# A change to a kernel

A Trainium2 kernel in raw Bass. Each change is traced through the code before it is run; then its result is given, and at the end why.

## The inputs

From the reference program:

~~~python
kernel_name = 'mk_conv_seq_d2_conv_nchw64_9b43a4'
_drawn_inputs = setup_inputs
def setup_inputs(seed: int = 0):
    np.random.seed(seed)
    _w = jnp.asarray
    def _rec_inputs():
        import jax
        import jax.numpy as jnp
        _gk = jax.random.key(seed)
        x = -0.0005207 + 1.001 * jax.random.normal(jax.random.fold_in(_gk, 1), (8, 64, 64, 64), jnp.float32)
        return x
    x = _rec_inputs()
    def _L0_conv_setup():
        import jax, jax.numpy as jnp
        import numpy as np
        INTER = 32
        def conv1x1(x, w, b):
            return jnp.einsum('bchw,oc->bohw', x, w) + b[None, :, None, None]
        key = jax.random.key(seed)
        ks = jax.random.split(key, 12)
        B, C, H, W = (8, 64, 64, 64)
        inter = INTER
        s_in = 1.0 / np.sqrt(C)
        s_int = 1.0 / np.sqrt(inter)
        return {'x': jax.random.normal(ks[0], (B, C, H, W), jnp.float32), 'g_w': jax.random.normal(ks[1], (inter, C), jnp.float32) * s_in, 'g_b': jax.random.normal(ks[2], (inter,), jnp.float32) * s_in, 'theta_w': jax.random.normal(ks[3], (inter, C), jnp.float32) * s_in, 'theta_b': jax.random.normal(ks[4], (inter,), jnp.float32) * s_in, 'phi_w': jax.random.normal(ks[5], (inter, C), jnp.float32) * s_in, 'phi_b': jax.random.normal(ks[6], (inter,), jnp.float32) * s_in, 'W_w': jax.random.normal(ks[7], (C, inter), jnp.float32) * s_int, 'W_b': jax.random.normal(ks[8], (C,), jnp.float32) * s_int, 'Wz1_w': jax.random.normal(ks[9], (C, inter), jnp.float32) * s_int, 'Wz1_b': jax.random.normal(ks[10], (C,), jnp.float32) * s_int, 'mb': jax.random.normal(ks[11], (inter, 256), jnp.float32)}
    _L0_conv_all = _L0_conv_setup()
    _L0_conv_in = {k: v for k, v in _L0_conv_all.items() if k in ('g_w', 'g_b', 'theta_w', 'theta_b', 'phi_w', 'phi_b', 'W_w', 'W_b', 'Wz1_w', 'Wz1_b', 'mb', )}
    del _L0_conv_all
    def _L1_conv_setup():
        import jax, jax.numpy as jnp
        import numpy as np
        key = jax.random.key(seed)
        k1, k2 = jax.random.split(key)
        B, C, H, W = (8, 64, 64, 64)
        x = jax.random.normal(k1, (B, C, H, W), dtype=jnp.float32)
        stdv = 1.0 / np.sqrt(C)
        weight = jax.random.uniform(k2, (C, C), dtype=jnp.float32, minval=-stdv, maxval=stdv)
        return {'x': x, 'weight': weight}
    _L1_conv_all = _L1_conv_setup()
    _L1_conv_in = {k: v for k, v in _L1_conv_all.items() if k in ('weight', )}
    del _L1_conv_all
    return {
        "x": x,
        "L0_conv_g_w": _L0_conv_in["g_w"],
        "L0_conv_g_b": _L0_conv_in["g_b"],
        "L0_conv_theta_w": _L0_conv_in["theta_w"],
        "L0_conv_theta_b": _L0_conv_in["theta_b"],
        "L0_conv_phi_w": _L0_conv_in["phi_w"],
        "L0_conv_phi_b": _L0_conv_in["phi_b"],
        "L0_conv_W_w": _L0_conv_in["W_w"],
        "L0_conv_W_b": _L0_conv_in["W_b"],
        "L0_conv_Wz1_w": _L0_conv_in["Wz1_w"],
        "L0_conv_Wz1_b": _L0_conv_in["Wz1_b"],
        "L0_conv_mb": _L0_conv_in["mb"],
        "L1_conv_weight": _L1_conv_in["weight"],
    }
def setup_inputs(seed=0):
    import zlib
    import numpy as np
    out = dict(_drawn_inputs(seed))
    spreads = {}
    factors = {'L0_conv_phi_b': 2.844}
    for name, (base, spread) in spreads.items():
        noise = np.random.default_rng([zlib.crc32(name.encode()), seed]).standard_normal(out[name].shape)
        drawn = base * np.exp(spread * noise) if base else spread * noise
        out[name] = jnp.asarray(drawn.astype(out[name].dtype))
    for name, factor in factors.items():
        out[name] = (out[name] * factor).astype(out[name].dtype)
    return out
~~~

## The kernel

This version passes the check below. Parts that the changes do not touch are left out, as marked.

~~~python
from contextlib import ExitStack
import concourse.bass as bass
from concourse import mybir
ALU = mybir.AluOpType
ACT = mybir.ActivationFunctionType
AX_X = mybir.AxisListType.X
F32 = mybir.dt.float32
F16 = mybir.dt.float16
BF16 = mybir.dt.bfloat16
U32 = mybir.dt.uint32
RMAX = bass.bass_isa.ReduceOp.max
P = 128
GROUP = 512
# ... lines 14 to 17 left out
def non_local_then_graph(nc, x, weights_in, wstat_in, bstat_in, out_w_in, out_b_in, g_bias_in,
                         bank_in, bank_t_in, ident_in, out):
    B, C, N = x.shape
    I = C // 2
    NG = N // GROUP
    NK = N // GROUP
    NC = N // P
    PER = GROUP // P
    BANK = bank_in.shape[1]
    BC = BANK // P
    S0 = 3 * I
    R0 = S0 + 2
    R1 = C + 2
    MAIN = [2 * I + 1, C + 1]
    BANKW = I + 1
    ACC = [PER * (MAIN[0] + BANKW), PER * MAIN[1]]
# ... lines 34 to 39 stand in the diff
        return b * NG + g
    def tile0(b, layer, g):
        return group_no(b, g) * T[layer]
    def splits0(who, b, layer, g):
        return group_no(b, g) * SPLITS[layer][who]
# ... lines 45 to 51 left out
    with ExitStack() as ctx:
        def sb(name, shape, dt):
            return ctx.enter_context(nc.sbuf_tensor(name, shape, dt))
        def psum(name, shape, dt):
            return ctx.enter_context(nc.psum_tensor(name, shape, dt))
        def sem(name):
            return ctx.enter_context(nc.semaphore(name))
        def sem_pair(name):
            return [sem(f"{name}_{layer}") for layer in range(2)]
# ... lines 61 to 68 left out
        b_out = sb("b_out", [P, 1], F32)
        g_bias = sb("g_bias", [P, PER * I], F32)
        bank = sb("bank", [P, BANK], F32)
        bank_t = sb("bank_t", [P, BC, I], F32)
        bank_val = sb("bank_val", [P, BC, 2 * I + 1], F16)
# ... lines 74 to 76 left out
        zero16 = sb("zero16", [32, GROUP], F16)
        x_sb = sb("x_sb", [P, N], F32)
        x16 = sb("x16", [P, N], F16)
        full32 = sb("full32", [S0, 2, GROUP], F32)
        q0 = sb("q0", [P, N], F16)
# ... lines 82 to 87 stand in the diff
        x1_full = sb("x1_full", [P, GROUP], F32)
        q1a = sb("q1a", [P, N], F16)
        k1a = sb("k1a", [P, N], F16)
        q1b = sb("q1b", [P, N], F16)
        k1b = sb("k1b", [P, N], F16)
        v1 = sb("v1", [P, NC, 2 * C + 1], F16)
        out_sb = sb("out_sb", [C, N], F32)
        w_exp = [sb(f"w_exp_{n}", [P, PER, GROUP], F32) for n in range(2)]
        w_rest = [sb(f"w_rest_{n}", [P, PER, GROUP], F16) for n in range(2)]
        e_bank = sb("e_bank", [P, BC, GROUP], F32)
        e_bank_rest = sb("e_bank_rest", [P, BC, GROUP], F16)
        bank_max = sb("bank_max", [C + 2, GROUP], F16)
        max_part = [sb(f"max_part_{n}", [P, PER, NK], F32) for n in range(2)]
# ... lines 101 to 103 left out
        recip = [sb(f"recip_{n}", [P, 2 * PER], F32) for n in range(2)]
        y_sum = sb("y_sum", [P, PER * I], F32)
        y_norm = [sb(f"y_norm_{n}", [P, PER, C], F32) for n in range(2)]
        y_t = sb("y_t", [C, GROUP], F32)
# ... lines 108 to 113 stand in the diff
        bound = sb("bound", [P, 6], F32)
        w_clamp = sb("w_clamp", [P, 5], F32)
        pow_up = sb("pow_up", [P, 6], F32)
# ... lines 117 to 145 stand in the diff
        scale_step = sem("scale_step")
        scale0_ready = sem("scale0_ready")
        scale1_ready = sem("scale1_ready")
        x_hi_ready = sem("x_hi_ready")
        x16_ready = sem("x16_ready")
        theta_psum_ready = sem("theta_psum_ready")
        phi_psum_ready = sem("phi_psum_ready")
        v_psum_ready = sem_pair("v_psum_ready")
        theta_ready = sem("theta_ready")
        phi_ready = sem("phi_ready")
# ... lines 156 to 158 left out
        stack0_ready = sem("stack0_ready")
        x1_hi_ready = sem("x1_hi_ready")
        x1_lo_ready = sem("x1_lo_ready")
# ... lines 162 to 176 left out
        y_seen = sem("y_seen")
        yt_psum_ready = sem_pair("yt_psum_ready")
        yt_free = sem_pair("yt_free")
        proj_psum_ready = sem("proj_psum_ready")
        x1_ready = sem("x1_ready")
# ... lines 182 to 190 left out
        exp_upper = [w_exp[n][:, :, :].bitcast(BF16) for n in range(2)]
        bank_upper = e_bank[:, :, :].bitcast(BF16)
        def upper(view, slot, first, count):
            return view[:, slot, 2 * first + 1:2 * (first + count):2]
# ... lines 195 to 224 stand in the diff
            sp.wait_ge(out_stored, (B * NG + 1) * 16)
        @block.tensor
        def _(pe):
            def row_tile(b, layer, g, kt, i):
                pe.wait_ge(row_free[layer], tile0(b, layer, g) + kt * PER + i + 1)
                queries = bass.ds(g * GROUP + i * P, P)
                keys = bass.ds(kt * GROUP, GROUP)
                if layer == 0:
                    mm = pe.matmul(row_ps[:, 0, :], q0[0:S0, queries], k0[0:S0, keys],
# ... lines 234 to 301 left out
            def turn_maxima(live, layer, g):
                images = dict(live)
                if layer == 0 and len(live) == 2:
                    pe.wait_ge(max_rows_ready[1], group_no(images[1], g) + 1)
                pe.wait_ge(max_cols_ready[layer], group_no(images[layer], g) + 1)
# ... lines 307 to 315 left out
            def clear_sums(b, layer, g):
                pe.wait_ge(acc_free[layer], group_no(b, g) + 1)
# ... lines 318 to 331 left out
            def last_steps(live, g, nxt, nxt2):
                kt = NK - 1
                for layer, b, s in last_order(live):
# ... lines 335 to 346 left out
                    elif nxt:
                        if ahead == T[layer]:
                            pe.wait_ge(max_rows_ready[layer], group_no(b, g + 1) + 1)
# ... lines 350 to 356 left out
            def turn_rows(live, layer, g):
# ... lines 358 to 361 left out
                elif layer == 0:
                    pe.wait_ge(yt_free[1], group_no(images[1], g) + 2)
                else:
                    pe.wait_ge(yt_free[0], group_no(images[0], g) + 1)
                pe.wait_ge(y_ready[layer], n + 2)
                pe.sem_inc(y_seen, 1)
# ... lines 368 to 370 left out
            def project_out(b, g):
                pe.wait_ge(yt_free[0], group_no(b, g) + 2)
                pe.wait_ge(x1_ready, group_no(b, g) + 1)
                pe.matmul(proj_ps[:, :], w_out[:, :], y_t[:, :], start=True, stop=True)\
# ... lines 375 to 381 stand in the diff
                        hooks[1][3] = lambda: turn_rows(live, 1, g - 1)
# ... lines 383 to 403 stand in the diff
                    pe.matmul(ps[:, i * w:(i + 1) * w], stack[:, tokens], w16[:, 0, c0:c1],
                              start=True, stop=False)
                    mm = pe.matmul(ps[:, i * w:(i + 1) * w], stack[:, tokens], w16[:, 1, c0:c1],
                                   start=False, stop=True)
                mm.then_inc(v_psum_ready[layer], 1)
# ... lines 409 to 412 left out
            def fill(live):
                images = dict(live)
                def tile(j, rows):
# ... lines 416 to 423 stand in the diff
                        pe.wait_ge(v_ready[1], n + 1)
                        project_values(1, j)
                    if rows:
# ... lines 427 to 439 stand in the diff
                    tile(j, True)
                if 0 in images:
                    pe.wait_ge(stack0_ready, group_no(images[0] + 1, 0) + 1)
                row_tiles(live, 0, NK - 1)
# ... lines 444 to 447 left out
                for layer, b in live:
                    pe.wait_ge(v_ready[layer], group_no(b + 1, 0) + 1)
            def passes(live):
                for layer, b in live:
                    turn_maxima(live, layer, 0)
                for layer, b in live:
                    pe.wait_ge(max_rows_ready[layer], group_no(b, 0) + 1)
# ... lines 455 to 480 left out
        def _(act):
            def exp_tile(b, layer, g, kt, c):
# ... lines 483 to 485 left out
                by = (logit[:, 0:1], scales1[:, LOGIT1])[layer]
                act.activation(w_exp[layer][:, c % PER, :], col_ps[:, layer, :], ACT.Exp,
                               scale=by).then_inc(exp_ready[layer], 1)
            def exp_bank(b, g, c):
# ... lines 490 to 492 left out
                act.activation(e_bank[:, c, :], col_ps[:, 0, :], ACT.Exp,
                               scale=logit[:, 1:2]).then_inc(exp_ready[0], 1)
            def max_rows(b, layer, g):
                act.wait_ge(max_psum_ready[layer], group_no(b, g) + 1)
                cols = bass.ds(g * GROUP, GROUP)
                if layer == 0:
                    act.activation(bank_max[C:C + 2, :], turn_ps[C:C + 2, :], ACT.Copy)
                    act.activation(q0[S0:R0, cols], turn_ps[S0:R0, :], ACT.Copy).then_inc(max_rows_ready[0], 1)
                else:
                    act.activation(q1b[C:R1, cols], turn_ps[C:R1, :], ACT.Copy).then_inc(max_rows_ready[1], 1)
            def take_sums(b, layer, g):
                act.wait_ge(exp_free[layer], tile0(b, layer, g) + T[layer] + PER)
                act.wait_ge(y_ready[layer], group_no(b, g) + 1)
                act.activation(acc_sb[layer][:, 0:ACC[layer]], acc_ps[layer][:, 0:ACC[layer]], ACT.Copy)\
                    .then_inc(acc_free[layer], 1)
            def group(live, g, nxt):
                with act.Fori(0, NK - 1) as kt:
                    for c in range(2, PER + 2):
                        for layer, b in live:
                            exp_tile(b, layer, g, kt, c)
                for layer, b, s in last_order(live):
                    tile = s + 2
                    if nxt and layer == 1 and tile == T[1] - 1:
                        max_rows(b, 1, g + 1)
                    if tile < NC:
                        exp_tile(b, layer, g, NK - 1, tile - NC + PER)
                    elif tile < T[layer]:
                        exp_bank(b, g, tile - NC)
                    elif nxt:
                        exp_tile(b, layer, g + 1, 0, tile - T[layer])
                    if nxt and layer == 0 and tile == T[0] - 1:
                        max_rows(b, 0, g + 1)
                for layer, b in live:
                    take_sums(b, layer, g)
            def passes(live):
# ... lines 528 to 531 left out
                        exp_tile(b, layer, 0, 0, tile)
                with act.Fori(0, NG - 1) as g:
                    group(live, g, True)
# ... lines 535 to 563 stand in the diff
                                act.wait_ge(stack0_ready, n + 1)
                            act.activation(full32[:, i, :], ps[0:S0, :], ACT.Identity,
                                           scale=factor[0:S0, i:i + 1], bias=b_scaled[0:S0, i:i + 1])
                            act.activation(stack[0:S0, cols], ps[0:S0, :], ACT.Identity,
                                           scale=factor[0:S0, i:i + 1], bias=b_scaled[0:S0, i:i + 1])\
                                .then_inc(done, 1)
                    if 1 in images:
# ... lines 571 to 576 stand in the diff
            round_of([(0, 0)])
            with act.Fori(0, B - 1) as b:
                round_of([(1, b), (0, b + 1)])
            round_of([(1, B - 1)])
        @block.gpsimd
        def _(pool):
            def split(b, layer, g, kt, c):
# ... lines 584 to 630 stand in the diff
            round_of([(1, B - 1)])
        @block.vector
        def _(v):
            def powers(peaks, width):
                bits = peaks.bitcast(U32)
# ... lines 636 to 645 stand in the diff
                v.tensor_copy(bound[:, 3:4], peak_all[:, :]).then_inc(scale_step, 1)
                v.wait_ge(scale_step, n + 2)
                v.scalar_tensor_tensor(bound[:, 4:5], bound[:, 2:3], stat_all[:, 4:5], out_const[:, :],
                                       ALU.mult, ALU.add).then_inc(scale_step, 1)
                v.wait_ge(scale_step, n + 3)
                v.tensor_tensor(bound[:, 4:5], bound[:, 4:5], peak_all[:, :], ALU.add).then_inc(scale_step, 1)
                v.wait_ge(scale_step, n + 4)
                v.tensor_tensor(bound[:, 5:6], bound[:, 4:5], stat_all[:, 3:4], ALU.mult).then_inc(scale_step, 1)
                v.wait_ge(scale_step, n + 5)
                v.tensor_scalar(bound[:, :], bound[:, :], TINY, None, ALU.max).then_inc(scale_step, 1)
# ... lines 656 to 661 stand in the diff
                v.tensor_scalar(sc1, pow_up[:, 4:6], 4.0, None, ALU.mult)
                v.tensor_scalar(inv1, pow_dn[:, 4:6], 0.125, None, ALU.mult).then_inc(scale_step, 1)
                v.wait_ge(scale_step, n + 8)
                v.scalar_tensor_tensor(factor[:, :], scale0[:, 0:3], inv0[:, 3:4], w_i[:, 0:3],
                                       ALU.mult, ALU.mult)
# ... lines 667 to 673 stand in the diff
                v.tensor_tensor(scales1_next[:, LOGIT1], inv1[:, 0:1], inv1[:, 0:1], ALU.mult)
                v.scalar_tensor_tensor(lift[:, 0:1], scale0[:, 0:1], LIFT, scale0[:, 1:2],
                                       ALU.mult, ALU.mult).then_inc(scale_step, 1)
                v.scalar_tensor_tensor(lift[:, 1:2], scale0[:, 1:2], LIFT / BANK_SCALE, w_s[:, 4:5],
                                       ALU.mult, ALU.mult)
                v.scalar_tensor_tensor(scales1_next[:, LIFT1], sc1[:, 0:1], LIFT, sc1[:, 0:1],
                                       ALU.mult, ALU.mult).then_inc(scale_step, 1)
                v.wait_ge(scale_step, n + 10)
# ... lines 682 to 696 stand in the diff
                chunks = bass.ds(j * PER, PER)
                dst = (v0, v1)[layer]
                lo = (I, C + 1)[layer]
                v.tensor_copy(dst[:, chunks, 0:w], here).then_inc(v_hi_ready[layer], 1)
                v.wait_ge(v_hi_ready[layer], n + 1)
                v.tensor_tensor(dst[:, chunks, lo:lo + w], here, dst[:, chunks, 0:w], ALU.subtract)\
                    .then_inc(v_ready[layer], 1)
# ... lines 704 to 707 left out
            def bank_row_max(b, g, t):
                v.wait_ge(row_ready[0], tile0(b, 0, g) + NC + t + 1)
                v.tensor_reduce(neg_max[0][:, PER + 2 * t:PER + 2 * t + 2],
                                row_ps[:, 0, :].rearrange("p (i k) -> p i k", k=BANK),
                                AX_X, ALU.max, negate=True).then_inc(row_free[0], 1)
# ... lines 713 to 730 left out
            def split_after(b, layer, g, kt, c):
# ... lines 732 to 734 left out
                v.tensor_tensor(w_rest[layer][:, c + 1, :], w_exp[layer][:, c + 1, :],
                                upper(exp_upper[layer], c + 1, 0, GROUP), ALU.subtract).then_inc(split_v[layer], 1)
# ... lines 737 to 744 left out
            def last_steps(live, g, nxt, nxt2):
                kt = NK - 1
                for layer, b, s in last_order(live):
# ... lines 748 to 756 left out
                    elif s == NC:
                        v.wait_ge(exp_ready[0], tile0(b, 0, g) + NC + 2)
                        v.tensor_tensor(e_bank_rest[:, 1, :], e_bank[:, 1, :], upper(bank_upper, 1, 0, GROUP),
                                        ALU.subtract).then_inc(split_v[0], 1)
            def normalise(b, layer, g):
# ... lines 762 to 765 left out
                by = recip[layer][:, 0:PER].unsqueeze(2)
                if layer:
                    v.reciprocal(recip[1][:, 0:PER], main[:, :, C]).then_inc(norm_step[1], 1)
# ... lines 769 to 776 left out
                v.reciprocal(recip[0][:, PER:], side[:, :, I]).then_inc(norm_step[0], 1)
                v.tensor_tensor(half, main[:, :, 0:I], main[:, :, I:2 * I], ALU.add).then_inc(norm_step[0], 1)
# ... lines 779 to 781 left out
                v.scalar_tensor_tensor(y_norm[0][:, :, I:C], side[:, :, 0:I], w_i[:, 4:5],
                                       recip[0][:, PER:].unsqueeze(2).broadcast_to([P, PER, I]),
                                       ALU.mult, ALU.mult).then_inc(y_ready[0], 1)
            def take_rows(b, layer, g):
                v.wait_ge(yt_psum_ready[layer], group_no(b, g) + 1)
                cols = bass.ds(g * GROUP, GROUP)
                if layer == 0:
                    v.tensor_copy(y_t[:, :], turn_ps[0:C, :]).then_inc(yt_free[0], 1)
# ... lines 790 to 803 stand in the diff
                        hooks[2][0] = lambda: take_rows(images[1], 1, g - 1)
# ... lines 805 to 815 stand in the diff
                with v.Fori(0, NG - 2) as g:
# ... lines 817 to 856 stand in the diff
                        bank_row_max(images[0], 0, t)
                for layer, b in live:
                    group_maxima(b, layer, 0)
# ... lines 860 to 865 left out
            v.memset(k0[S0:R0, :], 1.0).then_inc(consts_set, 1)
            v.memset(k1b[C:R1, :], 1.0).then_inc(consts_set, 1)
            v.memset(v0[:, :, 2 * I:2 * I + 1], 1.0).then_inc(consts_set, 1)
            v.memset(v1[:, :, C:C + 1], 1.0).then_inc(consts_set, 1)
            v.memset(bank_val[:, :, I:I + 1], 1.0).then_inc(consts_set, 1)
            for layer in range(2):
# ... lines 872 to 878 stand in the diff
            v.tensor_tensor(b_out[:, :], b_out2[:, 0:1], b_out2[:, 1:2], ALU.add).then_inc(consts_set, 1)
            v.tensor_reduce(stat[:, 0:6], w_stat[:, :, :], AX_X, ALU.add, apply_absolute_value=True)\
                .then_inc(stats_ready, 1)
            v.tensor_reduce(stat[:, 6:11], b_stat[:, :].unsqueeze(2), AX_X, ALU.max,
                            apply_absolute_value=True).then_inc(stats_ready, 1)
            v.tensor_reduce(stat[:, 11:15], w_stat[:, 0:4, :], AX_X, ALU.max, apply_absolute_value=True)\
                .then_inc(stats_ready, 1)
            v.tensor_reduce(stat[:, 15:16], bank[:, :], AX_X, ALU.max, apply_absolute_value=True)\
# ... lines 887 to 900 left out
            v.tensor_scalar(w_i[:, :], pow_dn[:, 0:5], 0.125, None, ALU.mult).then_inc(setup_step, 1)
# ... lines 902 to 905 left out
            v.tensor_scalar(bank32[:, :], bank[:, :], w_s[:, 4:5], None, ALU.mult).then_inc(setup_step, 1)
            v.wait_ge(setup_step, 7)
            v.tensor_copy(w16[:, 0, :], w_scaled[:, :])
            v.tensor_copy(bank_val[:, :, 0:I], bank_t[:, :, :])
            v.tensor_copy(bank_stack[:, :], bank32[:, :]).then_inc(setup_step, 1)
            v.wait_ge(setup_step, 8)
            v.tensor_tensor(w16[:, 1, :], w_scaled[:, :], w16[:, 0, :], ALU.subtract)
            v.tensor_tensor(bank_val[:, :, I + 1:], bank_t[:, :, :], bank_val[:, :, 0:I],
# ... lines 914 to 919 stand in the diff
            round_of([(1, B - 1)])
def kernel(x, L0_conv_g_w, L0_conv_g_b, L0_conv_theta_w, L0_conv_theta_b, L0_conv_phi_w, L0_conv_phi_b,
           L0_conv_W_w, L0_conv_W_b, L0_conv_Wz1_w, L0_conv_Wz1_b, L0_conv_mb, L1_conv_weight):
# ... lines 923 to 927 left out
    def rows(t):
# ... lines 929 to 936 left out
    arrays = {
# ... lines 938 to 941 left out
        "bstat": np.stack([np.tile(a(t), P // t.shape[0]) for t in (
            L0_conv_theta_b, L0_conv_phi_b, L0_conv_g_b, L0_conv_W_b, L0_conv_Wz1_b)], axis=1),
        "out_w": np.concatenate([np.tile(a(L0_conv_W_w).T, (1, 2)), np.tile(a(L0_conv_Wz1_w).T, (1, 2))], axis=0),
        "out_b": np.stack([np.tile(a(L0_conv_W_b), 2), np.tile(a(L0_conv_Wz1_b), 2)], axis=1),
        "g_bias": np.tile(a(L0_conv_g_b), (P, GROUP // P)),
# ... lines 947 to 958 left out
~~~

## The check

Each version is built for the chip and then run in the instruction-level simulator with its race detector on. The run must end, and the outputs must be finite and agree with the reference within bounds. A version can fail by a data race, a semaphore race, a deadlock, NaN or inf, wrong values, a read of memory that it has not written, or a refusal by the build. The simulator fills memory that was never written with NaN and refuses most reads of bytes that still belong to an earlier tile. The race detector takes semaphore waits and drains, with what follows from them, as order. Queue order serves between TensorE's matmuls and transposes, except in the row-tile case below; on another engine it does not order a compute instruction's write after an earlier compute instruction's read, whatever the distance. It also counts as data races, when nothing orders them, two engines on one PSUM bank and 32-partition quadrant, reads included; two matmuls from different row tiles of one tiling mode into one bank and quadrant; and two Pool instructions in which different Q7 cores both read or both write the same 16 partitions, the cores being counted from each operand's start partition. A wait on an engine's compute instruction covers its earlier compute instructions. Most reads of SBUF or PSUM bytes last written under another tensor's name are refused, padding included.

## Change 1, to the kernel above

~~~diff
--- before.py
+++ after.py
@@ -34,6 +34,7 @@
     T = [NC + BC, NC]
     BANK_SCALE = float(I) ** -0.5
     WCOLS = [(0, S0), (S0, 2 * S0), (2 * S0, 2 * S0 + I), (2 * S0 + I, 2 * S0 + I + C)]
+    HEAD = 5
     assert S0 <= 96 and BC == 2 and PER == 4 and NG == NK and B > 2
     SPLITS = [(NK + 1, 3 * NK + 1), (2 * NK, 2 * NK)]
     def group_no(b, g):
@@ -82,6 +83,7 @@
         k0 = sb("k0", [P, N], F16)
         bank32 = sb("bank32", [P, BANK], F32)
         bank_stack = sb("bank_stack", [P, BANK], F16)
+        x_keep = sb("x_keep", [P, GROUP], F32)
         v0 = sb("v0", [P, NC, 2 * I + 1], F16)
         v32 = [sb("v32_0", [P, PER * I], F32), sb("v32_1", [P, PER * C], F32)]
         x1 = sb("x1", [P, N], F32)
@@ -108,6 +110,7 @@
         NSTAT = 6 + 5 + 4 + 1
         stat = sb("stat", [P, NSTAT], F32)
         stat_all = sb("stat_all", [P, NSTAT], F32)
+        peak_part = sb("peak_part", [P, NG], F32)
         peak = sb("peak", [P, 1], F32)
         peak_all = sb("peak_all", [P, 1], F32)
         out_const = sb("out_const", [P, 1], F32)
@@ -117,29 +120,33 @@
         pow_dn = sb("pow_dn", [P, 6], F32)
         w_s = sb("w_s", [P, 5], F32)
         w_i = sb("w_i", [P, 5], F32)
-        scale0 = sb("scale0", [P, 4], F32)
-        inv0 = sb("inv0", [P, 4], F32)
-        factor = sb("factor", [P, 3], F32)
-        b_scaled = sb("b_scaled", [P, 2], F32)
+        SCALES = 24
+        scales_next = sb("scales_next", [P, SCALES], F32)
+        scales_now = sb("scales_now", [P, SCALES], F32)
+        scales1 = sb("scales1", [P, 7], F32)
         g_bias_scaled = sb("g_bias_scaled", [P, PER * I], F32)
-        logit = sb("logit", [P, 2], F32)
-        lift = sb("lift", [P, 2], F32)
-        scales1_next = sb("scales1_next", [P, 7], F32)
-        scales1 = sb("scales1", [P, 7], F32)
+        def layer0_scales(tile):
+            return [tile[:, a:e] for a, e in ((0, 4), (4, 8), (8, 11), (11, 13), (13, 15), (15, 17))]
+        scale0, inv0, factor, b_scaled, logit, lift = layer0_scales(scales_now)
         SC1, INV1, FACTOR1, LOGIT1, LIFT1 = (slice(0, 2), slice(2, 4), slice(4, 5), slice(5, 6), slice(6, 7))
         row_ps = psum("row_ps", [P, 2, GROUP], F32)
         col_ps = psum("col_ps", [P, 2, GROUP], F32)
         acc_ps = [psum(f"acc_ps_{n}", [P, GROUP], F32) for n in range(2)]
         turn_ps = psum("turn_ps", [P, GROUP], F32)
         proj_ps = psum("proj_ps", [P, GROUP], F32)
+        theta_ps, v0_ps = col_ps[:, 0, :], col_ps[:, 1, :]
         phi_ps, v1_ps = acc_ps
         weights_loaded = sem("weights_loaded")
         x_loaded = sem("x_loaded")
+        x_last_loaded = sem("x_last_loaded")
         out_stored = sem("out_stored")
         consts_set = sem("consts_set")
         stats_ready = sem("stats_ready")
         stats_all_ready = sem("stats_all_ready")
         setup_step = sem("setup_step")
+        peak_part_ready = sem("peak_part_ready")
+        image_kept = sem("image_kept")
+        scales1_set = sem("scales1_set")
         peak_ready = sem("peak_ready")
         peak_seen = sem("peak_seen")
         peak_all_ready = sem("peak_all_ready")
@@ -195,30 +202,37 @@
         block = ctx.enter_context(nc.Block())
         @block.sync
         def _(sp):
-            def load_group(b, g):
+            def load_group(b, g, done):
                 cols = bass.ds(g * GROUP, GROUP)
                 for half in range(2):
                     sp.dma_start(x_sb[half * C:(half + 1) * C, cols],
-                                 x[bass.ds(b, 1), :, cols].rearrange("a c n -> (a c) n")).then_inc(x_loaded, 16)
+                                 x[bass.ds(b, 1), :, cols].rearrange("a c n -> (a c) n")).then_inc(done, 16)
             def store_group(b, g):
                 cols = bass.ds(g * GROUP, GROUP)
                 sp.wait_ge(yt_free[1], group_no(b, g) + 2)
                 sp.dma_start(out[bass.ds(b, 1), :, cols].rearrange("a c n -> (a c) n"),
                              out_sb[:, cols]).then_inc(out_stored, 16)
-            def reload_group(b, g):
-                sp.wait_ge(x1_ready, group_no(b, g) + 2)
-                load_group(b + 1, g)
             sp.sem_inc(out_stored, 16)
-            with sp.Fori(0, NG) as g:
-                load_group(0, g)
+            with sp.Fori(0, NG - 1) as g:
+                load_group(0, g, x_loaded)
+            load_group(0, NG - 1, x_last_loaded)
             for dst, src in WEIGHT_LOADS:
                 sp.dma_start(dst, src).then_inc(weights_loaded, 16)
-            with sp.Fori(0, NG) as g:
-                reload_group(0, g)
+            with sp.Fori(0, NG - 1) as g:
+                sp.wait_ge(x1_ready, group_no(0, g) + 2)
+                load_group(1, g, x_loaded)
+            sp.wait_ge(image_kept, 1)
+            load_group(1, NG - 1, x_last_loaded)
             with sp.Fori(0, B - 2) as b:
-                with sp.Fori(0, NG) as g:
+                with sp.Fori(0, NG - 1) as g:
                     store_group(b, g)
-                    reload_group(b + 1, g)
+                    sp.wait_ge(x1_ready, group_no(b + 1, g) + 2)
+                    load_group(b + 2, g, x_loaded)
+                sp.wait_ge(image_kept, b + 2)
+                load_group(b + 2, NG - 1, x_last_loaded)
+                store_group(b, NG - 1)
+            sp.sem_inc(x_loaded, (NG - 1) * 32)
+            sp.sem_inc(x_last_loaded, 32)
             with sp.Fori(B - 2, B) as b:
                 with sp.Fori(0, NG) as g:
                     store_group(b, g)
@@ -375,7 +389,7 @@
                     .then_inc(proj_psum_ready, 1)
             def head(live, g, nxt, finish):
                 images = dict(live)
-                hooks = {kt: {} for kt in range(4)}
+                hooks = {kt: {} for kt in range(HEAD)}
                 hooks[0]["clear"] = True
                 if finish:
                     if 1 in images:
@@ -383,21 +397,21 @@
                     if 0 in images:
                         hooks[2][1] = lambda: turn_rows(live, 0, g - 1)
                         hooks[3][1] = lambda: project_out(images[0], g - 1)
-                for kt in range(4):
+                for kt in range(HEAD):
                     steps(live, g, kt, nxt, hooks[kt])
             def rest(live, g, nxt, nxt2):
-                with pe.Fori(4, NK - 1) as kt:
+                with pe.Fori(HEAD, NK - 1) as kt:
                     steps(live, g, kt, nxt)
                 last_steps(live, g, nxt, nxt2)
             def project_image(j):
                 cols = bass.ds(j * GROUP, GROUP)
-                for ps, (c0, c1), done in ((proj_ps, WCOLS[0], theta_psum_ready),
+                for ps, (c0, c1), done in ((theta_ps, WCOLS[0], theta_psum_ready),
                                            (phi_ps, WCOLS[1], phi_psum_ready)):
                     pe.matmul(ps[0:S0, :], w16[:, 0, c0:c1], x16[:, cols], start=True, stop=False)
                     pe.matmul(ps[0:S0, :], w16[:, 1, c0:c1], x16[:, cols], start=False, stop=True)\
                         .then_inc(done, 1)
             def project_values(layer, j):
-                stack, ps, (c0, c1) = ((x16, proj_ps, WCOLS[2]), (q1a, v1_ps, WCOLS[3]))[layer]
+                stack, ps, (c0, c1) = ((x16, v0_ps, WCOLS[2]), (q1a, v1_ps, WCOLS[3]))[layer]
                 w = c1 - c0
                 for i in range(PER):
                     tokens = bass.ds(j * GROUP + i * P, P)
@@ -416,8 +430,10 @@
                     if 0 in images:
                         n = group_no(images[0], j)
                         pe.wait_ge(x16_ready, n + 1)
+                        pe.wait_ge(phi_ready, n + 1)
+                        project_image(j)
                         pe.wait_ge(v_ready[0], n + 1)
-                        project_image(j)
+                        project_values(0, j)
                     if 1 in images:
                         n = group_no(images[1], j)
                         pe.wait_ge(x1_lo_ready, n + 2)
@@ -427,13 +443,8 @@
                         if 0 in images:
                             pe.wait_ge(stack0_ready, group_no(images[0], j) + 1)
                         row_tiles(live, 0, j - 1)
-                    if 0 in images:
-                        pe.wait_ge(phi_ready, group_no(images[0], j) + 1)
-                        project_values(0, j)
                 for layer, b in live:
                     pe.wait_ge(acc_free[layer], group_no(b, 0) + 1)
-                if 0 in images:
-                    pe.wait_ge(x1_ready, group_no(images[0], 0) + 1)
                 pe.sem_inc(y_seen, 1)
                 tile(0, False)
                 with pe.Fori(1, NK) as j:
@@ -535,29 +546,29 @@
                 group(live, NG - 1, False)
             def fill(live):
                 images = dict(live)
-                if 1 in images:
-                    act.wait_ge(scale1_ready, images[1] + 1)
-                if 0 in images:
-                    act.wait_ge(scale0_ready, images[0] + 1)
-                with act.Fori(0, NK) as j:
+                def image_hi(j):
+                    cols = bass.ds(j * GROUP, GROUP)
+                    act.activation(x16[:, cols], x_sb[:, cols], ACT.Copy, scale=scale0[:, 3:4])\
+                        .then_inc(x_hi_ready, 1)
+                def x1_hi(j):
+                    cols = bass.ds(j * GROUP, GROUP)
+                    n = group_no(images[1], j)
+                    act.wait_ge(x1_ready, n + 2)
+                    act.wait_ge(x1_lo_ready, n + 1)
+                    by = scales1[:, 0:1]
+                    act.activation(k1a[:, cols], x1[:, cols], ACT.Copy, scale=by)
+                    act.activation(x1_full[:, :], x1[:, cols], ACT.Copy, scale=by)
+                    act.activation(q1a[0:C, cols], x1[0:C, cols], ACT.Copy, scale=by[0:C])
+                    act.activation(q1b[0:C, cols], x1[0:C, cols], ACT.Copy, scale=by[0:C])\
+                        .then_inc(x1_hi_ready, 1)
+                def tile(j, more):
                     cols = bass.ds(j * GROUP, GROUP)
                     if 0 in images:
-                        act.activation(x16[:, cols], x_sb[:, cols], ACT.Copy, scale=scale0[:, 3:4])\
-                            .then_inc(x_hi_ready, 1)
-                    if 1 in images:
-                        n = group_no(images[1], j)
-                        act.wait_ge(x1_ready, n + 2)
-                        act.wait_ge(x1_lo_ready, n + 1)
-                        by = scales1[:, 0:1]
-                        act.activation(k1a[:, cols], x1[:, cols], ACT.Copy, scale=by)
-                        act.activation(x1_full[:, :], x1[:, cols], ACT.Copy, scale=by)
-                        act.activation(q1a[0:C, cols], x1[0:C, cols], ACT.Copy, scale=by[0:C])
-                        act.activation(q1b[0:C, cols], x1[0:C, cols], ACT.Copy, scale=by[0:C])\
-                            .then_inc(x1_hi_ready, 1)
-                    if 0 in images:
+                        if more:
+                            image_hi(j + 1)
                         n = group_no(images[0], j)
                         for i, (ps, stack, come, done) in enumerate(
-                                ((proj_ps, q0, theta_psum_ready, theta_ready),
+                                ((theta_ps, q0, theta_psum_ready, theta_ready),
                                  (phi_ps, k0, phi_psum_ready, phi_ready))):
                             act.wait_ge(come, n + 1)
                             if i == 0:
@@ -571,6 +582,17 @@
                         act.wait_ge(v_psum_ready[1], group_no(images[1], j) + 1)
                         act.activation(v32[1][:, :], v1_ps[:, 0:PER * C], ACT.Copy, scale=scales1[:, FACTOR1])\
                             .then_inc(v32_ready[1], 1)
+                        if more:
+                            x1_hi(j + 1)
+                if 0 in images:
+                    act.wait_ge(scale0_ready, images[0] + 1)
+                    image_hi(0)
+                if 1 in images:
+                    act.wait_ge(scale1_ready, images[1] + 1)
+                    x1_hi(0)
+                with act.Fori(0, NK - 1) as j:
+                    tile(j, True)
+                tile(NK - 1, False)
             def round_of(live):
                 fill(live)
                 passes(live)
@@ -584,47 +606,63 @@
                 pool.wait_ge(exp_ready[layer], tile0(b, layer, g) + kt * PER + c + 1)
                 pool.tensor_tensor(w_rest[layer][:, c, :], w_exp[layer][:, c, :],
                                    upper(exp_upper[layer], c, 0, GROUP), ALU.subtract).then_inc(split_p[layer], 1)
-            def group(live, g):
+            def group(live, g, last=False):
                 images = dict(live)
-                with pool.Fori(0, NK) as kt:
+                def tile(kt):
                     for c in (0, 2):
                         for layer, b in live:
                             split(b, layer, g, kt, c)
                     if 0 in images:
                         split(images[0], 0, g, kt, 3)
+                with pool.Fori(0, NK - 1) as kt:
+                    tile(kt)
+                if last and 0 in images:
+                    peak_over_partitions(images[0] + 1)
+                tile(NK - 1)
                 if 0 in images:
                     pool.wait_ge(exp_ready[0], tile0(images[0], 0, g) + NC + 1)
                     pool.tensor_tensor(e_bank_rest[:, 0, :], e_bank[:, 0, :], upper(bank_upper, 0, 0, GROUP),
                                        ALU.subtract).then_inc(split_p[0], 1)
+            def peak_over_partitions(b):
+                pool.wait_ge(peak_ready, b + 1)
+                pool.sem_inc(peak_seen, 1)
+                pool.partition_all_reduce(peak_all[:, :], peak[:, :], P, RMAX).then_inc(peak_all_ready, 1)
             def round_of(live):
                 images = dict(live)
+                def x1_lo(j, alone):
+                    cols = bass.ds(j * GROUP, GROUP)
+                    if not alone:
+                        pool.wait_ge(stack0_ready, group_no(images[0], j) + 1)
+                    pool.wait_ge(x1_hi_ready, group_no(images[1], j) + 1)
+                    pool.tensor_tensor(k1b[0:C, cols], x1_full[0:C, :], k1a[0:C, cols], ALU.subtract)
+                    pool.tensor_tensor(q1a[C:P, cols], x1_full[C:P, :], k1a[C:P, cols], ALU.subtract)\
+                        .then_inc(x1_lo_ready, 1)
+                def stack0_lo(j):
+                    cols = bass.ds(j * GROUP, GROUP)
+                    n = group_no(images[0], j)
+                    if 1 in images:
+                        pool.wait_ge(x1_lo_ready, group_no(images[1], j) + 2)
+                    pool.wait_ge(theta_ready, n + 1)
+                    pool.tensor_tensor(q0[I:2 * I, cols], full32[I:2 * I, 0, :], q0[I:2 * I, cols],
+                                       ALU.subtract)
+                    pool.wait_ge(phi_ready, n + 2)
+                    pool.tensor_tensor(k0[2 * I:S0, cols], full32[2 * I:S0, 1, :], k0[2 * I:S0, cols],
+                                       ALU.subtract).then_inc(stack0_ready, 1)
+                if 1 in images:
+                    x1_lo(0, True)
+                with pool.Fori(0, NK - 1) as j:
+                    if 0 in images:
+                        stack0_lo(j)
+                    if 1 in images:
+                        x1_lo(j + 1, 0 not in images)
                 if 0 in images:
-                    pool.wait_ge(peak_ready, images[0] + 1)
-                    pool.sem_inc(peak_seen, 1)
-                    pool.partition_all_reduce(peak_all[:, :], peak[:, :], P, RMAX).then_inc(peak_all_ready, 1)
-                with pool.Fori(0, NK) as j:
-                    cols = bass.ds(j * GROUP, GROUP)
-                    if 1 in images:
-                        if 0 in images:
-                            pool.wait_ge(stack0_ready, group_no(images[0], j) + 1)
-                        pool.wait_ge(x1_hi_ready, group_no(images[1], j) + 1)
-                        pool.tensor_tensor(k1b[0:C, cols], x1_full[0:C, :], k1a[0:C, cols], ALU.subtract)
-                        pool.tensor_tensor(q1a[C:P, cols], x1_full[C:P, :], k1a[C:P, cols], ALU.subtract)\
-                            .then_inc(x1_lo_ready, 1)
-                    if 0 in images:
-                        n = group_no(images[0], j)
-                        if 1 in images:
-                            pool.wait_ge(x1_lo_ready, group_no(images[1], j) + 2)
-                        pool.wait_ge(theta_ready, n + 1)
-                        pool.tensor_tensor(q0[I:2 * I, cols], full32[I:2 * I, 0, :], q0[I:2 * I, cols],
-                                           ALU.subtract)
-                        pool.wait_ge(phi_ready, n + 1)
-                        pool.tensor_tensor(k0[2 * I:S0, cols], full32[2 * I:S0, 1, :], k0[2 * I:S0, cols],
-                                           ALU.subtract).then_inc(stack0_ready, 1)
-                with pool.Fori(0, NG) as g:
+                    stack0_lo(NK - 1)
+                with pool.Fori(0, NG - 1) as g:
                     group(live, g)
+                group(live, NG - 1, last=True)
             pool.wait_ge(stats_ready, 8)
             pool.partition_all_reduce(stat_all[:, :], stat[:, :], P, RMAX).then_inc(stats_all_ready, 1)
+            peak_over_partitions(0)
             round_of([(0, 0)])
             with pool.Fori(0, B - 1) as b:
                 round_of([(1, b), (0, b + 1)])
@@ -636,10 +674,16 @@
                 v.tensor_scalar(pow_dn[:, 0:width].bitcast(U32), bits, EXPONENT, None, ALU.bitwise_and)
                 return v.tensor_scalar(pow_up[:, 0:width].bitcast(U32), bits, EXPONENT, EXPONENT,
                                        ALU.bitwise_xor, ALU.bitwise_and)
+            def peak_of_group(g):
+                v.tensor_reduce(peak_part[:, bass.ds(g, 1)], x_sb[:, bass.ds(g * GROUP, GROUP)], AX_X, ALU.max,
+                                apply_absolute_value=True).then_inc(peak_part_ready, 1)
+            def peak_of_next(b, g):
+                v.wait_ge(x_loaded, (b * (NG - 1) + g + 1) * 32)
+                peak_of_group(g)
             def image_scales(b):
                 n = b * 11
-                v.tensor_reduce(peak[:, :], x_sb[:, :], AX_X, ALU.max, apply_absolute_value=True)\
-                    .then_inc(peak_ready, 1)
+                v.wait_ge(peak_part_ready, group_no(b + 1, 0))
+                v.tensor_reduce(peak[:, :], peak_part[:, :], AX_X, ALU.max).then_inc(peak_ready, 1)
                 v.wait_ge(peak_all_ready, b + 1)
                 v.scalar_tensor_tensor(bound[:, 0:3], stat_all[:, 0:3], peak_all[:, 0:1], stat_all[:, 6:9],
                                        ALU.mult, ALU.add).then_inc(scale_step, 1)
@@ -656,6 +700,8 @@
                 v.wait_ge(scale_step, n + 6)
                 powers(bound[:, :], 6).then_inc(scale_step, 1)
                 v.wait_ge(scale_step, n + 7)
+                scale0, inv0, factor, b_scaled, logit, lift = layer0_scales(scales_next)
+                scales1_next = scales_next[:, SCALES - 7:]
                 sc1, inv1 = scales1_next[:, SC1], scales1_next[:, INV1]
                 v.tensor_scalar(scale0[:, :], pow_up[:, 0:4], 4.0, None, ALU.mult)
                 v.tensor_scalar(inv0[:, :], pow_dn[:, 0:4], 0.125, None, ALU.mult)
@@ -667,7 +713,6 @@
                 v.scalar_tensor_tensor(scales1_next[:, FACTOR1], sc1[:, 1:2], inv1[:, 0:1], w_i[:, 3:4],
                                        ALU.mult, ALU.mult)
                 v.tensor_tensor(b_scaled[:, :], b_stat[:, 0:2], scale0[:, 0:2], ALU.mult)
-                v.tensor_scalar(g_bias_scaled[:, :], g_bias[:, :], scale0[:, 2:3], None, ALU.mult)
                 v.tensor_tensor(logit[:, 0:1], inv0[:, 0:1], inv0[:, 1:2], ALU.mult)
                 v.scalar_tensor_tensor(logit[:, 1:2], inv0[:, 1:2], BANK_SCALE, w_i[:, 4:5],
                                        ALU.mult, ALU.mult)
@@ -682,15 +727,20 @@
                 v.tensor_scalar(lift[:, :], lift[:, :], LIFT_MOST, None, ALU.min)
                 v.tensor_scalar(scales1_next[:, LIFT1], scales1_next[:, LIFT1], LIFT_MOST, None, ALU.min)\
                     .then_inc(scale_step, 1)
-                v.wait_ge(scale_step, n + 11)
-                v.memset(recip[0][:, :], 1.0).then_inc(scale0_ready, 1)
+            def take_scales(b):
+                v.wait_ge(scale_step, (b + 1) * 11)
+                v.tensor_copy(scales1[:, :], scales_now[:, SCALES - 7:]).then_inc(scales1_set, 1)
+                v.wait_ge(scales1_set, b + 1)
+                v.tensor_copy(scales_now[:, :], scales_next[:, :]).then_inc(scale0_ready, 1)
+                v.wait_ge(scale0_ready, b + 1)
+                v.tensor_scalar(g_bias_scaled[:, :], g_bias[:, :], scale0[:, 2:3], None, ALU.mult)
             def values(b, layer, j):
                 n = group_no(b, j)
                 w = (I, C)[layer]
                 here = v32[layer][:, :]
                 if layer == 0:
                     v.wait_ge(v_psum_ready[0], n + 1)
-                    v.scalar_tensor_tensor(here, proj_ps[:, 0:PER * w], factor[:, 2:3], g_bias_scaled[:, :],
+                    v.scalar_tensor_tensor(here, v0_ps[:, 0:PER * w], factor[:, 2:3], g_bias_scaled[:, :],
                                            ALU.mult, ALU.add).then_inc(v32_ready[0], 1)
                 v.wait_ge(v32_ready[layer], n + 1)
                 here = here.rearrange("p (i c) -> p i c", c=w)
@@ -790,14 +840,15 @@
                 else:
                     v.tensor_tensor(out_sb[:, cols], turn_ps[0:C, :], x1[0:C, cols], ALU.add)\
                         .then_inc(yt_free[1], 1)
-            def add_image(b, g):
+            def add_image(b, g, last=False):
                 cols = bass.ds(g * GROUP, GROUP)
+                image = x_keep[:, :] if last else x_sb[:, cols]
                 v.wait_ge(proj_psum_ready, group_no(b, g) + 1)
-                v.scalar_tensor_tensor(x1[:, cols], proj_ps[:, :], b_out[:, :], x_sb[:, cols],
+                v.scalar_tensor_tensor(x1[:, cols], proj_ps[:, :], b_out[:, :], image,
                                        ALU.add, ALU.add).then_inc(x1_ready, 1)
             def head(live, g, nxt, finish):
                 images = dict(live)
-                hooks = {kt: {} for kt in range(4)}
+                hooks = {kt: {} for kt in range(HEAD)}
                 if finish:
                     hooks[0][3] = lambda: [normalise(b, layer, g - 1) for layer, b in live]
                     if 1 in images:
@@ -805,11 +856,17 @@
                     if 0 in images:
                         hooks[3][0] = lambda: take_rows(images[0], 0, g - 1)
                         hooks[3][3] = lambda: add_image(images[0], g - 1)
-                for kt in range(4):
+                        hooks[4][3] = lambda: peak_of_next(images[0] + 1, g - 1)
+                for kt in range(HEAD):
                     steps(live, g, kt, nxt, hooks[kt])
             def rest(live, g, nxt, nxt2):
-                with v.Fori(4, NK - 1) as kt:
+                with v.Fori(HEAD, NK - 1) as kt:
                     steps(live, g, kt, nxt)
+                if not nxt and 0 in dict(live):
+                    next_image = dict(live)[0] + 1
+                    v.wait_ge(x_last_loaded, (next_image + 1) * 32)
+                    peak_of_group(NG - 1)
+                    image_scales(next_image)
                 last_steps(live, g, nxt, nxt2)
             def passes(live):
                 head(live, 0, True, False)
@@ -817,40 +874,48 @@
                     rest(live, g, True, True)
                     head(live, g + 1, True, True)
                 rest(live, NG - 2, True, False)
+                images = dict(live)
+                if 0 in images:
+                    v.tensor_copy(x_keep[:, :], x_sb[:, (NG - 1) * GROUP:]).then_inc(image_kept, 1)
                 head(live, NG - 1, False, True)
                 rest(live, NG - 1, False, False)
                 for layer, b in live:
                     normalise(b, layer, NG - 1)
+                if 0 in images:
+                    take_scales(images[0] + 1)
                 for layer, b in live:
                     take_rows(b, layer, NG - 1)
-                    if layer == 0:
-                        add_image(b, NG - 1)
+                if 0 in images:
+                    v.memset(q1b[C:R1, :], 0.0).then_inc(scale1_ready, 1)
+                    add_image(images[0], NG - 1, last=True)
             def row_maxima(live, g, kt):
                 for i in range(PER):
                     for layer, b in live:
                         row_max(b, layer, g, kt, i)
             def fill(live):
                 images = dict(live)
-                def tile(j, rows):
+                def image_lo(j):
                     cols = bass.ds(j * GROUP, GROUP)
+                    v.wait_ge(x_hi_ready, group_no(images[0], j) + 1)
+                    v.scalar_tensor_tensor(x16[C:P, cols], x_sb[C:P, cols], scale0[C:P, 3:4], x16[C:P, cols],
+                                           ALU.mult, ALU.subtract).then_inc(x16_ready, 1)
+                def tile(j, rows, more):
                     if 0 in images:
-                        v.wait_ge(x_hi_ready, group_no(images[0], j) + 1)
-                        v.scalar_tensor_tensor(x16[C:P, cols], x_sb[C:P, cols], scale0[C:P, 3:4], x16[C:P, cols],
-                                               ALU.mult, ALU.subtract).then_inc(x16_ready, 1)
+                        if more:
+                            image_lo(j + 1)
+                        values(images[0], 0, j)
                     if rows:
                         row_maxima(live, 0, j - 1)
-                    for layer, b in live:
-                        values(b, layer, j)
+                    if 1 in images:
+                        values(images[1], 1, j)
+                if 0 in images:
+                    image_lo(0)
                 if 1 in images:
-                    v.tensor_copy(scales1[:, :], scales1_next[:, :])
                     v.wait_ge(out_stored, (group_no(images[1], 0) + 1) * 16)
-                    v.memset(q1b[C:R1, :], 0.0).then_inc(scale1_ready, 1)
-                if 0 in images:
-                    v.wait_ge(x_loaded, group_no(images[0] + 1, 0) * 32)
-                    image_scales(images[0])
-                tile(0, False)
-                with v.Fori(1, NK) as j:
-                    tile(j, True)
+                tile(0, False, True)
+                with v.Fori(1, NK - 1) as j:
+                    tile(j, True, True)
+                tile(NK - 1, True, False)
                 row_maxima(live, 0, NK - 1)
                 if 0 in images:
                     for t in range(BC):
@@ -872,7 +937,7 @@
                 for free, count in ((row_free, 1), (exp_free, PER), (acc_free, 1), (y_ready, 1), (yt_free, 1),
                                     (v_ready, 1)):
                     v.sem_inc(free[layer], count)
-            for free in (x1_ready, stack0_ready, x1_lo_ready):
+            for free in (x1_ready, stack0_ready, x1_lo_ready, phi_ready):
                 v.sem_inc(free, 1)
             v.wait_ge(weights_loaded, WEIGHTS_IN)
             v.tensor_copy(ident16[:, :], ident[:, :]).then_inc(consts_set, 1)
@@ -914,6 +979,13 @@
                             ALU.subtract).then_inc(consts_set, 3)
             v.tensor_tensor(bank_stack[I:2 * I, :], bank32[I:2 * I, :], bank_stack[I:2 * I, :],
                             ALU.subtract).then_inc(setup_step, 1)
+            v.wait_ge(x_loaded, (NG - 1) * 32)
+            v.wait_ge(x_last_loaded, 32)
+            with v.Fori(0, NG) as g:
+                peak_of_group(g)
+            v.memset(scales_now[:, :], 1.0)
+            image_scales(0)
+            take_scales(0)
             round_of([(0, 0)])
             with v.Fori(0, B - 1) as b:
                 round_of([(1, b), (0, b + 1)])
~~~

### Trace

1. Hunks in order. Sizes: B=8, C=64, N=4096, NG=NK=8, PER=4, P=128.
- `HEAD = 5`: five unrolled steps in PE and vector `head`.
- New SBUF: `x_keep`, `peak_part`, `scales_next` and `scales_now` of 24 columns. `scale0`…`lift` become views of `scales_now`.
- PSUM: `theta_ps` and `v0_ps` alias the two `col_ps` banks and replace `proj_ps` in fill.
- New semaphores: `x_last_loaded`, `peak_part_ready`, `image_kept`, `scales1_set`.
- SP: the last group loads on `x_last_loaded` after `image_kept`; two closing `sem_inc`.
- PE fill: waits `phi_ready`, moves `project_values(0, j)` up, drops the `x1_ready` wait.
- ACT, Pool and vector fills run one tile ahead. Pool moves the peak reduction into the last group and waits `phi_ready` at `n + 2`.
- Vector: per-group peaks, `take_scales`, `x_keep` copy, `phi_ready` preset, new setup.

2. Is `x_loaded` met ambiguously? The setup waits `(NG - 1) * 32` = 224 for 14 DMAs. Image 1's first load waits `x1_ready` ≥ 2, which comes much later, so 224 is the full count. `peak_of_next(1, 0)` waits (7+0+1)·32 = 256, which is the two halves of group 0. Group 1's load waits `x1_ready` ≥ 3, raised by `add_image(0, 1)` in the next head, after that wait has passed. In the middle, `peak_of_next(2, 0)` waits 480 = 448 + 32. Only one pair is in flight at each of these `peak_of_next` waits.

3. The closing increments. Images 0..7 give 8·224 = 1792 on `x_loaded`. Then `sp.sem_inc(x_loaded, 224)` gives 2016 in one step. In the round with layer-0 image 7, `peak_of_next(8, g)` waits (56+g+1)·32 = 1824…2016. Two questions arise.
- Can the increment meet an earlier wait? It is issued after `load_group(7, NG-1, x_last_loaded)`, which follows `image_kept` ≥ 7, and after `store_group(5, 7)`.
- In round (1,5),(0,6), vector raises `image_kept` to 7 before `head(live, NG-1, ...)`. But SP must first pass `x1_ready` ≥ group_no(6,6)+2, raised at hook [3][3] of that head, and load group 6. `peak_of_next(7, 6)` at hook [4][3] waits 1792.
- `store_group(5, 7)` waits `yt_free[1]` ≥ 49. That is raised by `take_rows(5, 1, 7)` at the end of `passes`, after both `peak_of_next(7, 6)` and `x_last_loaded` ≥ 256.

So the closing increments follow those waits through `yt_free[1]`, and both loads have completed. The later waits 1824…2016 and 288 are met by one increment alone. This closes.

4. Reload against the peak read of `x_sb`. Group g of image b+1 is read by `peak_of_group` in round b, and is overwritten after `add_image(b+1, g)` raises `x1_ready`, which is a later vector instruction and covers it. Group 7 is overwritten after `image_kept`, raised by the `x_keep` copy. ACT's `image_hi(7)` read is covered through `x_hi_ready`, which vector waited on in `image_lo`.

5. `x_keep`. The copy writes it. `add_image(last=True)` reads it after `proj_psum_ready`, whose chain passes through `yt_free[0]` from the later `take_rows`. The next round's copy comes after ACT's wait on `x1_ready` ≥ n+2 and the chains back to vector. For round (0,0) into (1,0),(0,1), `x1_hi(7)` waits `x1_ready` ≥ 9, which closes it.

6. `peak_part` and `peak`. `image_scales(b)` waits `peak_part_ready` ≥ 8(b+1): the setup gives 8, and each round gives 7+1. The next write of a `peak_part` column follows `peak_all_ready`, which follows `peak_ready`. `peak` is rewritten after vector waited `peak_all_ready`. `peak_all` is rewritten by Pool after `peak_ready`, a later vector instruction than its reads.

7. Deadlock around the peak. Vector blocks in `image_scales` before `last_steps` of group 7. Pool reaches `peak_over_partitions` after tiles kt 0..6, which need exps up to tile 27. `x_last_loaded` needs SP past group 6's load, which depends on `add_image(b, 6)` in the head; that is done. `store_group(b, 6)` needs `take_rows` at hook [2][0], also done. Whether exp 27 needs vector's `last_steps` lies in the left-out `steps` lines; ACT's loop over kt 0..6 runs tiles up to 29, two ahead, so tile 27 belongs to step kt 6.

8. Unwritten bytes. `scales_next` columns 0..16 and 17..23 are all written: sc1 2, inv1 2, FACTOR1, LOGIT1, LIFT1. `scale_step` still counts 11, since the removed memset raised `scale0_ready`, which is now raised by the copy. In `take_scales(0)`, `scales1` is copied from `scales_now[:, 17:]`, written by `v.memset(scales_now[:, :], 1.0)`. The memset has no increment, but the later `peak_ready` reduce leads to `peak_all_ready`, which vector waits on, so it is covered. `recip[0]` loses its memset; `recip[0][:, PER:]` is written in `normalise`, and the first half lies in left-out lines.

9. `take_scales(b+1)` overwriting scales in use. It runs after `normalise` of group 7, whose waits are left out; it reads `acc_sb`, written by `take_sums` after all exps on ACT, which covers the reads of `logit` and `scales1`. `scales1` receives image b's layer-1 scales, which is right for the next round. For vector's own reads of `lift`, the wait on `scale_step` ≥ 11(b+2) covers everything before the last scale instruction; group 7 has no next maxima. The `scales_now` copy waits `scales1_set`. In the final round (1,7), `scales1` was set by `take_scales(8)`, which is correct.

10. `g_bias_scaled` is written last in `take_scales` with no increment. `values(b, 0, 0)` reads it after `v_psum_ready[0]`. PE raises that after `x16_ready`, from `image_lo(0)`, a later vector instruction, so it is ordered. The `q1b[C:R1]` memset: PE's reads of `q1b` are covered by the `take_rows` wait on `yt_psum_ready[1]`. In round (0,0) the `q1b` memset has no prior reader. `scale1_ready` counts b+1 as ACT expects.

11. PSUM aliasing. `theta_ps` at fill start: ACT's exps on `col_ps` come before `image_hi(0)`, which leads to `x16_ready`, so PE is ordered after them. For j ≥ 1, `phi_ready` ≥ n+1 with the preset means the phi copy of n−1 is done, which covers the earlier theta reads and the `phi_ps` reads. `v0_ps` is guarded by `v_ready[0]` ≥ n+1. On leaving fill, PE waits `stack0_ready` and `v_ready` at the full count before the column matmuls. `proj_ps` is now used only by `project_out`, which waits `x1_ready`, so the dropped wait is harmless. Pool's `phi_ready` ≥ n+2 matches the preset.

12. Pipelined fill. ACT's `x1_hi(j+1)` waits `x1_lo_ready` ≥ n+1, meaning `x1_lo(j)` is done, which guards `x1_full`. Pool's `x1_lo(j+1)` waits `stack0_ready` ≥ group_no(images[0], j+1)+1, met by `stack0_lo(j)`. `x1_lo(0, True)` skips that wait; the Pool instructions before it are the splits and the peak reduction, on other tensors, and the previous `stack0_lo` is long covered. With layer 1 alone, consecutive `x1_lo` calls are chained by `x1_hi_ready`. The pair starting at partitions 0 and 64 touches disjoint partitions. ACT's `image_hi(j+1)` writes columns PE is not yet reading. No cycle appears: PE tile j needs `v_ready[0]` of j−1, which vector gives before `row_maxima`.

13. Forecast. The counts agree and each moved access has a closing wait. The riskiest points are the closing `sp.sem_inc(x_loaded, ...)`, ordered by the `yt_free[1]` wait in `store_group(b, NG - 1)`, and the `scales_now` overwrite, which rests on the waits in `normalise`. A pass is expected, with a race in left-out lines the next most likely outcome.

Verdict before the run: it passes the check (chance of passing: 62 in 100).

### Result

The version passed the check.

## Why change 1 passed

A near version failed with a data race:

~~~text
RaceCondition: Single-core race (core 0)
WRITE(peak_part) without proper synchronization with prior op WRITE(peak_part) which is DVE instruction #34, but this WRITE is only synchronized with DVE instructions through #30.
Prior Instruction I-11047 : DVE Memset wait:S[x_last_loaded]>=32 out=[dt.float32@peak_part_set:[[8, 128], [1, 8]]] mode=Const constant=0 
Current Instruction I-11053 : DVE TensorReduce out=[dt.float32@peak_part_set:R[DVE_tmp_11062][[8, 128], [1, 1]]] in=[dt.float32@x_sb_set:R[DVE_tmp_11058][[4096, 128], [1, 512]]] op=AluOpType.max axis=AxisListType.X apply_absolute_value=True  update:S[peak_part_ready]++1
~~~

From that version to this one:

~~~diff
--- before.py
+++ after.py
@@ -982,5 +982,4 @@
             v.wait_ge(x_loaded, (NG - 1) * 32)
             v.wait_ge(x_last_loaded, 32)
-            v.memset(peak_part[:, :], 0.0)
             with v.Fori(0, NG) as g:
                 peak_of_group(g)
~~~

The setup's first writes of `peak_part` were the fragile place. The near version ran `v.memset(peak_part[:, :], 0.0)` directly before the `peak_of_group` loop. Its message names that pair: I-11047, the memset, with no increment, and I-11053, the `tensor_reduce` into one column. The reduce was synchronized only through DVE #30, and the memset is #34.

The deciding rule comes from the message: two VectorE writes of the same bytes need a semaphore wait or a drain between them, as the check counts order, and queue order does not serve. The Trainium skill, "VectorE: DVE Perf Modes", reports the same-engine hazard for a read after a write. It does not say so for a write after a write, so the message is stricter. The chip case is not run.

This version drops the memset and needs none. `with v.Fori(0, NG) as g` writes all 8 columns, and `v.wait_ge(peak_part_ready, group_no(b + 1, 0))` waits for 8 before the read. Later rewrites follow `v.wait_ge(peak_all_ready, b + 1)`, which follows `peak_ready` through Pool.

The remaining `v.memset(scales_now[:, :], 1.0)` also carries no increment. It is issued before the reduce that raises `peak_ready`, so the same wait orders it before `take_scales(0)` reads and overwrites `scales_now`.

The trace in hindsight. Steps 6 and 8 decided it: the `peak_part_ready` count, and `peak_all_ready` covering both the column rewrites and the `scales_now` memset. The counts 224, 256, 480, 1792, 1824 to 2016, 49 and 288 recompute.

Step 11 is false in "`proj_ps` is now used only by `project_out`": `add_image` reads it too, and the `x1_ready` wait orders that read.

Step 12's "on other tensors" is true of the splits but does not settle the order, since the check's Pool rule speaks of partitions. The order likely comes through `x1_hi_ready`. Steps 7, 8 (`recip[0]`) and 9 rested on left-out lines. The pass settles those doubts for the simulator only.

To carry over. When a change adds a VectorE memset without an increment, find the next access to those bytes, a write on the same engine included, and name the wait on a later VectorE instruction, or the explicit drain, that lies between them. Also check whether the following loop writes every column before the first read, which makes the memset unnecessary.
